# A change to a kernel

A Trainium2 kernel in raw Bass. Each change is traced through the code before it is run; then its result is given, and at the end why.

## The inputs

From the reference program:

~~~python
kernel_name = 'mk_lm_tower_d2_tok_ids512_r4_a0b03f'
~~~

The reference program's inputs, by name, type and shape:

~~~text
x: int32 [4, 512]
itok_BS_0_4999: int32 [4, 512]
fside_BS_numeric_value: float32 [4, 512]
mask_BS_i1_0: int32 [4, 512]
L0_tok_event_table: float32 [5000, 128]
L0_tok_value_table: float32 [1250, 128]
L0_tok_w1: float32 [1, 64]
L0_tok_b1: float32 [64]
L0_tok_w2: float32 [64, 128]
L0_tok_b2: float32 [128]
L0_attn_Wq: float32 [128, 128]
L0_attn_bq: float32 [128]
L0_attn_Wk: float32 [128, 128]
L0_attn_bk: float32 [128]
L0_attn_Wv: float32 [128, 128]
L0_attn_bv: float32 [128]
L0_attn_Wo: float32 [128, 128]
L0_attn_bo: float32 [128]
L0_ffn_Wq: float32 [128, 1024]
L0_ffn_bq: float32 [1024]
L0_ffn_keys: float32 [8, 2, 64, 64]
L0_ffn_w_down: float32 [4096, 128]
L0_ffn_w_up: float32 [4096, 128]
L1_attn_w_q: float32 [128, 512]
L1_attn_w_k: float32 [128, 512]
L1_attn_w_v: float32 [128, 512]
L1_attn_w_out: float32 [512, 128]
L1_attn_b_out: float32 [128]
L1_ffn_gate_weight: float32 [128, 16]
L1_ffn_w1: float32 [16, 128, 128]
L1_ffn_b1: float32 [16, 128]
L1_ffn_w2: float32 [16, 128, 128]
L1_ffn_b2: float32 [16, 128]
~~~

## The kernel

This version passes the check below. Parts that the changes do not touch are left out, as marked.

~~~python
import concourse.bass as bass
from concourse import mybir
from contextlib import ExitStack
# ... lines 4 to 11 stand in the diff
    B, S, D = 4, 512, 128
    TPB = S // P
    NT = B * TPB
    EPS = 1e-5
    HD = tok_w1.shape[0]
    H = 8
# ... lines 18 to 22 left out
    NK, TOP = 64, 8
    HK = H * TOP
    NU, NV = 128, 32
# ... lines 26 to 31 stand in the diff
    EMB = (0, 4, 5, 6)
    VD, VP = GP - 1, GP + 1
    LOGITS = (0, 1, 6)
    GATED = 9
    with ExitStack() as ctx:
        def sb(name, shape, dt=F32):
            return ctx.enter_context(nc.sbuf_tensor(name, shape, dt))
        def sem(name):
            return ctx.enter_context(nc.semaphore(name))
        bank = [ctx.enter_context(nc.psum_tensor(f"bank{i}", [P, 512], F32))[:, :] for i in range(2)]
# ... lines 42 to 47 stand in the diff
        mhalf = sb("mhalf", [P, TPB * H])
        phalf = sb("phalf", [P, TPB * H])
        def h_tile(t):
            return h[:, ds(t * D, D)]
        stats = sb("stats", [P, TPB, 6])
        mv = sb("mv", [P, TPB, 2])
        veps = sb("veps", [P, TPB])
        rstd = sb("rstd", [P, TPB])
        xn = sb("xn", [P, TPB, D])
        xnT = sb("xnT", [P, S])
# ... lines 58 to 67 left out
        wd_t = sb("wd", [P, NV * P])
        wu_t = sb("wu", [P, NV * D])
        wd = wd_t[:].rearrange("p (v u) -> p v u", v=NV)
# ... lines 71 to 74 left out
            def sb(self, name, shape, dt=F32):
                return self.stack.enter_context(nc.sbuf_tensor(name, shape, dt))
# ... lines 77 to 92 left out
        idx_v = sb("idx_v", [P, NT], I32)
        mask_i = sb("mask_i", [P, NT], I32)
        mask_f = sb("mask_f", [P, NT])
# ... lines 96 to 107 left out
        q4 = qkv0[:, :, 0:D].rearrange("p j (h d) -> p j h d", h=H)
        k4 = qkv0[:, :, D:2 * D].rearrange("p j (h d) -> p j h d", h=H)
        qa = q_aug[:].rearrange("p (j h) a -> p j h a", j=TPB)
# ... lines 111 to 157 stand in the diff
        wo1 = sD.sb("wo1", [P, H, D])
        wq1 = wd_t[:, 0:1024]
# ... lines 160 to 171 left out
        rmax = sE.sb("rmax", [P, 2, NT])
# ... lines 173 to 180 left out
        consts, v_zero = sem("consts_ready"), sem("v0_cleared")
# ... lines 182 to 186 left out
        class LN:
            def __init__(self, n):
                self.var = sem(n + "_var_ready")
                self.rstd = sem(n + "_rstd_ready")
                self.xn = sem(n + "_xn_ready")
                self.ps = sem(n + "_xnT_in_psum")
                self.sb = sem(n + "_xnT_in_sbuf")
        lnB, lnC, lnD, lnE = LN("lnB"), LN("lnC"), LN("lnD"), LN("lnE")
        class ATT:
            def __init__(self, n, mem, oT, group, scale):
                self.mem, self.oT, self.group, self.scale = mem, oT, group, scale
# ... lines 198 to 209 left out
                self.add = sem(n + "_h_added")
        a0, a1 = ATT("a0", mB, oT0, HPG, 1.0), ATT("a1", mD, oT1, 1, DH1 ** -0.5)
        qkv_ps, qkv_sb = sem("qkv_in_psum"), sem("qkv_in_sbuf")
        squares, dev_rdy, k_aug_rdy = sem("squares"), sem("q_centred"), sem("k_aug_ready")
        sig2, sigma, nf, enf, aug = sem("q_var"), sem("q_sigma"), sem("q_nf"), sem("q_exp_nf"), sem("aug_ready")
# ... lines 215 to 228 stand in the diff
        hid_ps, hid_sb, y_ps, y_add, b2_ps = sem("hid_in_psum"), sem("hid_ready"), sem("y_in_psum"), sem("y_added"), sem("b2_in_psum")
        seq_done = sem("sequence_done")
# ... lines 231 to 233 left out
        def _(sp):
# ... lines 235 to 253 left out
            sp.wait_ge(a0.add, B)
            sp.dma_start(vals_t[:, 0:1024], pk_wqT).then_inc(ld_pk, 16)
            sp.dma_start(vals_t[:, 1024:2048], pk_keys).then_inc(ld_pk, 16)
            sp.wait_ge(relu_rdy, NT * NV // IG)
# ... lines 258 to 260 left out
            sp.wait_ge(ffn_add, NT)
# ... lines 262 to 270 left out
        def _(pool):
# ... lines 272 to 276 left out
            nc.gpsimd.affine_select(out=ident[:], in_=ident[:], compare_op=ALU.not_equal, fill=1.0, base=0,
                                    pattern=[[-1, P]], channel_multiplier=1).then_inc(consts, 1)
            def gather(b):
                for t in range(b * TPB, (b + 1) * TPB):
                    for rows, idx, table in ((ev_rows, idx_e, event_table), (vv_rows, idx_v, value_table)):
                        nc.gpsimd.indirect_dma_start(
                            out=rows[:, t * D:(t + 1) * D], out_offset=None, in_=table,
                            in_offset=bass.IndirectOffsetOnAxis(ap=idx[:, t:t + 1].bitcast(U32), axis=0)).then_inc(gath[b], 16)
# ... lines 285 to 287 left out
            def rstd_step(ln, i, n):
                pool.wait_ge(ln.var, i + 1)
                nc.gpsimd.tensor_tensor(rstd[:, 0:n], veps[:, 0:n], mhalf[:, 0:n], ALU.pow).then_inc(ln.rstd, 1)
            def normalise(a, b):
                m = a.mem
                for s in range(UNITS):
# ... lines 294 to 296 left out
                    nc.gpsimd.tensor_tensor(m.en[:, s % 3, :], m.e[:, s % 3, :],
                                            m.rrec[:, s % 4:s % 4 + 1].to_broadcast([P, S]),
                                            ALU.mult).then_inc(a.nr, 1)
            def powers0(b):
                rstd_step(lnB, b, TPB)
                if isinstance(b, int) and b == 0:
# ... lines 303 to 308 left out
            with pool.Fori(0, B - 1) as b:
                normalise(a0, b)
# ... lines 311 to 359 stand in the diff
                rstd_step(lnD, b + 1, TPB)
            normalise(a1, B - 1)
            with pool.Fori(0, B) as b:
                rstd_step(lnE, b, TPB)
        @block.scalar
        def _(act):
            def copy_xnT(ln, i, n=S, src=None, dst=None):
                act.wait_ge(ln.ps, i + 1)
                nc.scalar.copy(xnT[:, 0:n] if dst is None else dst,
                               bank[7][:, 0:n]).then_inc(ln.sb, 1)
            def attention(a, b, next_ln=None):
# ... lines 371 to 385 left out
                def outT(g):
                    act.wait_ge(a.pv, b * UNITS + TPB * a.group * (g + 1))
                    nc.scalar.copy(a.oT[:, g, :], bank[4 + g % 2]).then_inc(a.ots, 1)
# ... lines 389 to 399 left out
            for b in range(B):
                nc.scalar.activation(tanhT[0:HD, b * S:(b + 1) * S], num_b[:, b * S:(b + 1) * S], ACT.Tanh,
                                     bias=b1c[:, 0:1], scale=w1c[:, 0:1]).then_inc(tanh_done, 1)
            def heads0(b):
# ... lines 404 to 411 left out
                nc.scalar.copy(k_st[:, :, :, 0, :].bitcast(F32R), k_aug[:].unsqueeze(2).to_broadcast([P, TPB * H, 2, AUG])).then_inc(st_hi, 1)
# ... lines 413 to 417 left out
                for n in range(H):
                    act.wait_ge(augT_ps, b * 2 * H + n + 1)
                    nc.scalar.copy(mB.kT[:, 0, n, :], bank[n % 4][:, :]).then_inc(augT_act, 1)
                    if n == 3:
                        act.wait_ge(nf, b + 1)
                        nc.scalar.activation(st0[:, 6], st0[:, 5], ACT.Exp, scale=-1.0).then_inc(enf, 1)
                act.wait_ge(aug, b + 1)
                nc.scalar.copy(q_st[:, :, 0:2, :].bitcast(F32R), q_aug[:].unsqueeze(2).to_broadcast([P, TPB * H, 2, AUG])).then_inc(st_hi, 1)
                for n in range(0, H, 2):
                    act.wait_ge(augT_ps, b * 2 * H + H + n + 1)
                    nc.scalar.copy(mB.qT[:, n, :], bank[n % 4][:, :]).then_inc(augT_act, 1)
            copy_xnT(lnB, 0)
            heads0(0)
            with act.Fori(0, B - 1) as b:
                attention(a0, b, lnB)
                heads0(b + 1)
            attention(a0, B - 1)
# ... lines 435 to 486 stand in the diff
                    if c >= 2:
                        act.wait_ge(vals_pool, t * VP + c)
# ... lines 489 to 519 stand in the diff
                    src = bank[n % 4][:, :]
                    if n < H:
                        nc.scalar.mul(mD.qT[:, n, :], src, a1.scale).then_inc(p1_hi, 1)
                    elif n < 2 * H:
                        nc.scalar.copy(mD.kT[:, 0, n - H, :], src).then_inc(p1_hi, 1)
                    else:
                        nc.scalar.copy(mD.v[:, n - 2 * H, :, 0:DH1],
                                       src.rearrange("p (h d) -> p h d", h=H)).then_inc(p1_hi, 1)
            copy_xnT(lnD, 0)
            heads1(0)
            with act.Fori(0, B - 1) as b:
# ... lines 531 to 533 left out
            for b in range(B):
                act.wait_ge(lnE.ps, b + 1)
                nc.scalar.copy(xnT[:], bank[7][:, :])
                nc.scalar.copy(xnT_all[:, b * S:(b + 1) * S], bank[7][:, :]).then_inc(lnE.sb, 1)
# ... lines 538 to 547 left out
            def keep_y0(e):
                act.wait_ge(y_ps, e + 1)
                nc.scalar.copy(y0[:, e, :], bank[2 + e % 2]).then_inc(y0_sb, 1)
            gelu(0, 0)
            act.wait_ge(affT_ps, 1)
            nc.scalar.copy(affT, bank[7][:, :]).then_inc(affT_sb, 1)
            for e in range(1, NE):
                gelu(0, e)
                keep_y0(e - 1)
                if e == GATED + 1:
                    act.wait_ge(gN_ps, 1)
                    nc.scalar.copy(gN, bank[6][:, :]).then_inc(gN_rdy, 1)
# ... lines 560 to 564 left out
        def _(dve):
            V = nc.vector
            def ln_stats(ln, first, n):
                for j in range(n):
                    V.bn_stats(stats[:, j, :], h_tile(first + j))
                dve.drain()
                for j in range(n):
                    V.bn_aggr(mv[:, j, :], stats[:, j, :])
                dve.drain()
                V.tensor_scalar(veps[:, 0:n], mv[:, 0:n, 1], EPS, None, ALU.add).then_inc(ln.var, 1)
            def ln_scale(ln, i, first, n):
                if ln is lnE and i:
                    dve.wait_ge(ln.ps, i)
                dve.wait_ge(ln.rstd, i + 1)
                for j in range(n):
                    last = V.tensor_scalar(xn[:, j, :], h_tile(first + j), mv[:, j, 0:1], rstd[:, j:j + 1],
                                           ALU.subtract, ALU.mult)
                last.then_inc(ln.xn, 1)
            def layer_norm(ln, i, first, n):
                ln_stats(ln, first, n)
                ln_scale(ln, i, first, n)
            def attention(a, b, next_ln=None):
# ... lines 587 to 596 left out
                def expT_lo(s):
                    hd, j = s // TPB, s % TPB
                    dve.wait_ge(a.hi, b * UNITS + s + 1)
                    part = m.eT[:, hd % 2, :, :, j * P:(j + 1) * P]
# ... lines 601 to 625 left out
            def embed(b):
                span = slice(b * S, (b + 1) * S)
# ... lines 628 to 636 left out
            def heads0(b, before=None):
# ... lines 638 to 680 left out
                V.tensor_tensor(st0[:, 5], st0[:, 3], st0[:, 4], ALU.mult).then_inc(nf, 1)
# ... lines 682 to 690 left out
                V.tensor_tensor(qa[:, :, :, 0:DH0], q4, wide(10), ALU.mult)
# ... lines 692 to 694 left out
                V.tensor_tensor(q_st[:, :, 2:4, :].bitcast(F32R), q_aug[:].unsqueeze(2).to_broadcast([P, TPB * H, 2, AUG]),
                                q_st[:, :, 0:2, :], ALU.subtract).then_inc(st_lo, 1)
# ... lines 697 to 700 left out
            layer_norm(lnB, 0, 0, TPB)
            heads0(0)
            with dve.Fori(0, B - 1) as b:
                attention(a0, b, lnB)
                heads0(b + 1, b)
            attention(a0, B - 1)
            residual(a0, B - 1)
# ... lines 708 to 723 stand in the diff
                dve.drain()
                V.tensor_tensor(pe_[:], b8[:], b8[:, :, 0:1].to_broadcast([P, H, TOP]),
                                ALU.subtract).then_inc(best, 1)
# ... lines 727 to 841 stand in the diff
                for n in range(2 * H + TPB):
                    if n == 2 * H and before is not None:
                        residual(a1, before)
                    dve.wait_ge(p1_hi, b * (2 * H + TPB) + n + 1)
                    src = bank[n % 4][:, :]
                    if n < H:
                        half = mD.qT[DH1:P, n, :]
                        V.scalar_tensor_tensor(half, src[DH1:P, :], a1.scale, half.bitcast(F32),
                                               ALU.mult, ALU.subtract).then_inc(p1_lo, 1)
                    elif n < 2 * H:
                        V.tensor_tensor(mD.kT[:, 1, n - H, :], src, mD.kT[:, 0, n - H, :].bitcast(F32),
                                        ALU.subtract).then_inc(p1_lo, 1)
                    else:
                        part = mD.v[:, n - 2 * H, :, :]
                        V.tensor_tensor(part[:, :, DH1:P], src.rearrange("p (h d) -> p h d", h=H),
                                        part[:, :, 0:DH1].bitcast(F32), ALU.subtract).then_inc(p1_lo, 1)
            layer_norm(lnD, 0, 0, TPB)
# ... lines 859 to 874 left out
            V.tensor_tensor(l3, l3, rmax[:, 0].unsqueeze(2).to_broadcast([P, NT, NE]),
                            ALU.subtract).then_inc(lg_exp_in, 1)
# ... lines 877 to 881 left out
            V.tensor_tensor(aff.rearrange("p j b e -> p (j b) e")[:, :, 0:NE], l3,
                            rmax[:, 1].unsqueeze(2).to_broadcast([P, NT, NE]), ALU.mult).then_inc(aff_rdy, 1)
            dve.wait_ge(affT_sb, 1)
            for r in range(CAP // 8):
                src = work if r else affT
# ... lines 887 to 928 left out
        def _(pe):
            mm, tp = nc.tensor.matmul, nc.tensor.transpose
            def transpose_xn(ln, i, n=TPB):
                pe.wait_ge(ln.xn, i + 1)
                for j in range(n):
                    last = tp(bank[7][:, j * P:(j + 1) * P], xn[:, j, :], ident[:])
                last.then_inc(ln.ps, 1)
# ... lines 936 to 967 left out
            def project(a, b, wo, bo):
                pe.wait_ge(a.ots, b * a.groups + a.groups)
                for j in range(TPB):
                    dst = bank[6][:, j * D:(j + 1) * D]
# ... lines 972 to 990 left out
            def heads0(b, before=None):
                pe.wait_ge(lnB.sb, b + 1)
                for j in range(TPB):
                    mm(bank[j][:, 0:3 * D], xnT[:, j * P:(j + 1) * P], wqkv0[:], start=True, stop=True).then_inc(qkv_ps, 1)
# ... lines 995 to 997 left out
                for n in range(2 * H):
# ... lines 999 to 1005 left out
                    for j in range(TPB):
                        row = j * H + n % H
                        src = q_st[:, row, :, :].rearrange("p q a -> p (q a)") if n >= H else \
# ... lines 1009 to 1016 left out
            with pe.Fori(0, B - 1) as b:
# ... lines 1018 to 1021 left out
            pe.wait_ge(bq_b, 1)
            pe.wait_ge(ld_pk, 48)
            for k, lhs in enumerate((wqT_s, bqb_s)):
                for q in range(2):
                    for n in range(H // 2):
                        hd = q * (H // 2) + n
                        last = mm(bank[2 * k + q][:, n * P:(n + 1) * P], lhs[:, hd, :], keys_s[:, hd, :],
                                  start=True, stop=True)
# ... lines 1030 to 1109 stand in the diff
                for part in range(2):
                    last = mm(bank[LOGITS[s % 3]][:, :], mD.qT[:, hd, j * P:(j + 1) * P], mD.kT[:, part, hd, :],
                              start=(part == 0), stop=(part == 1))
# ... lines 1113 to 1116 left out
            def heads1(b, before=None):
                pe.wait_ge(lnD.sb, b + 1)
                for n in range(2 * H + TPB):
                    if n == 2 * H and before is not None:
# ... lines 1121 to 1123 left out
                    if n < 2 * H:
                        w = (wq1, wk1)[n // H][:, (n % H) * P:(n % H + 1) * P]
                        last = mm(bank[n % 4][:, :], w, xnT[:], start=True, stop=True)
# ... lines 1127 to 1192 left out
def kernel(**inputs):
# ... lines 1194 to 1197 left out
    P, H, NK = 128, 8, 64
# ... lines 1199 to 1246 left out
~~~

## The check

Each version is built for the chip and then run in the instruction-level simulator with its race detector on. The run must end, and the outputs must be finite and agree with the reference within bounds. A version can fail by a data race, a semaphore race, a deadlock, NaN or inf, wrong values, a read of memory that it has not written, or a refusal by the build. The simulator fills memory that was never written with NaN and refuses most reads of bytes that still belong to an earlier tile.

## Change 1, to the kernel above

~~~diff
--- before.py
+++ after.py
@@ -4,8 +4,8 @@
 def tower(nc, x_idx, val_idx, num_rows, mask_idx, event_table, value_table, tok_w1, tok_b1, tok_w2b2,
           a0_wqkv, a0_bqkv, a0_wo, a0_bo, pk_wqT, pk_bq, pk_keys, pk_down, pk_up,
           a1_wq, a1_wk, a1_wv, a1_wo, a1_bo, moe_gate, moe_w1, moe_b1, moe_w2, moe_b2, out):
-    F32, BF16, F32R = mybir.dt.float32, mybir.dt.bfloat16, mybir.dt.float32r
-    I32, U32 = mybir.dt.int32, mybir.dt.uint32
+    F32, F16, F32R = mybir.dt.float32, mybir.dt.float16, mybir.dt.float32r
+    I32, U32, U16 = mybir.dt.int32, mybir.dt.uint32, mybir.dt.uint16
     ALU, ACT, AX = mybir.AluOpType, mybir.ActivationFunctionType, mybir.AxisListType
     ds = bass.ds
     P = 128
@@ -26,6 +26,9 @@
     HALF = P // 2
     GT = 16
     GP = HALF // GT
+    T2 = HALF // 2
+    P_UNIT = 1024.0
+    NG = NV // 4
     IG = 4
     NE, CAP = 16, S // 16 * 2
     EP = 32
@@ -42,6 +45,7 @@
         quad = ctx.enter_context(nc.psum_tensor("quad", [P, 4, 512], F32))
         bank += [quad[:, i, :] for i in range(4)]
         bank += [ctx.enter_context(nc.psum_tensor(f"bank{i}", [P, 512], F32))[:, :] for i in (6, 7)]
+        uvpT16 = bank[7].bitcast(F16)[:, 256:256 + 4 * P].rearrange("p (n t) -> p n t", n=4)
         h = sb("h", [P, NT * D])
         ident = sb("ident", [P, P])
         ones = sb("ones", [P, P])
@@ -111,47 +115,47 @@
         ka = k_aug[:].rearrange("p (j h) a -> p j h a", j=TPB)
         sB.close()
         sC = Scope()
-        relu_in = sC.sb("relu_in", [P, NV, P])
+        relu_in_t = sC.sb("relu_in", [P, 2, NV, P])
         vals_t = sC.sb("vals", [P, NV * P])
         vals = vals_t[:].rearrange("p (v t) -> p v t", v=NV)
-        one_u_t = sC.sb("one_u", [P, NU, HALF], BF16)
-        iota_u_t = sC.sb("iota_u", [P, NU, HALF], BF16)
-        one_u, iota_u = one_u_t[:], iota_u_t[:]
-        one_v = sC.sb("one_v", [P, NV, HALF], BF16)
-        w_v = sC.sb("w_v", [P, 3, 2, NV, HALF], BF16)
-        iota8 = sC.sb("iota8", [P, 1, TOP])
+        one_u = sC.sb("one_u", [P, T2, NU, 2], F16)
+        one_v = sC.sb("one_v", [P, T2, NV, 2], F16)
+        w_v = sC.sb("w_v", [P, T2, 2, 2, NV, 2], F16)
+        iota_u = sC.sb("iota_u", [P, NU, 2], F16)
+        iota8 = sC.sb("iota8", [P, TOP, HK], F16)
+        ident16 = sC.sb("ident16", [P, P], F16)
         wqT_s = vals_t[:, 0:1024].rearrange("p (h d) -> p h d", h=H)
         keys_s = vals_t[:, 1024:2048].rearrange("p (h n) -> p h n", h=H)
         bqb_s = vals_t[:, 2048:3072].rearrange("p (h t) -> p h t", h=H)
         keyw = sC.sb("keyw", [P, H * P])
-        keyb = sC.sb("keyb", [1, 2, H * P], F32R)
-        ones_r = sC.sb("ones_r", [1, P], F32R)
-        sc = sC.sb("sc", [P, H, 2, NK])
+        keyb = sC.sb("keyb", [P, H * P], F32R)
+        ones_r = sC.sb("ones_r", [P, P], F32R)
+        sc = sC.sb("sc", [P, 2, H, 2, NK])
         m8 = sC.sb("m8", [P, H, 2, TOP])
         i8 = sC.sb("i8", [P, H, 2, TOP], U32)
-        i8f = sC.sb("i8f", [P, H, TOP])
+        i8e = sC.sb("i8e", [P, 2, TOP, H, TOP], F16)
         g_sb = sC.sb("g_sb", [P, 3, GT * NV])
         pair_s = sC.sb("pair_s", [P, H, TOP, TOP])
         b8 = sC.sb("b8", [P, H, TOP])
-        bi = sC.sb("bi", [P, H, TOP], U32)
-        bab = sC.sb("bab", [P, 2, HK], U32)
-        ext = sC.sb("ext", [P, 2, HK, TOP])
-        ij = sC.sb("ij", [P, 2, HK])
-        jhi = sC.sb("jhi", [P, HK])
-        uvp = sC.sb("uvp", [P, 3, 2, HK])
+        bi = sC.sb("bi", [P, H, TOP], U16)
+        bab = sC.sb("bab", [P, 2, HK], U16)
+        ext = sC.sb("ext", [P, 2, TOP, HK], F16)
+        ij = sC.sb("ij", [P, 2, HK], F16)
+        jhi = sC.sb("jhi", [P, HK], F16)
+        uvp = sC.sb("uvp", [P, 4, 2, HK], F16)
+        p32 = sC.sb("p32", [P, HK])
         pe_ = sC.sb("pe_", [P, H, TOP])
         pz = sC.sb("pz", [P, 2, H])
-        uT = sC.sb("uT", [P, HALF], BF16)
-        vT = sC.sb("vT", [P, HALF], BF16)
-        pT = sC.sb("pT", [P, HALF])
-        pres = sC.sb("pres", [P, 2, HALF])
-        psp = sC.sb("psp", [P, 3, HALF], BF16)
+        uv = sC.sb("uv", [P, 2, 2, HALF], F16)
+        psp = sC.sb("psp", [P, 2, T2, 2, 2, 2], F16)
         sC.close()
-        def weigh_args(c, k, bank_copy):
+        def weigh_args(t, c, k, weights):
             tok = slice(c * GT + k * GT // 2, c * GT + (k + 1) * GT // 2)
             return (vals.rearrange("p v (q t) -> p v q t", q=2)[:, :, :, tok],
-                    relu_in[:].rearrange("p v (q t) -> p v q t", q=2)[:, :, :, tok],
-                    bank_copy.rearrange("p (t q v) -> p v q t", q=2, v=NV), ALU.mult)
+                    relu_in_t[:, t % 2].rearrange("p v (q t) -> p v q t", q=2)[:, :, :, tok],
+                    weights.rearrange("p (t q v) -> p v q t", q=2, v=NV), ALU.mult)
+        def xnT_tile(t):
+            return xnT[:, (t % TPB) * P:(t % TPB + 1) * P]
         sD = Scope()
         mD = AttentionMemory("a1", sD, 2)
         oT1 = sD.sb("oT1", [P, H, S])
@@ -215,14 +219,13 @@
         st_hi, st_lo, v0_hi, v0_lo = sem("stack_hi"), sem("stack_lo"), sem("v0_hi"), sem("v0_lo")
         augT_ps, augT_act, augT_dve = sem("augT_in_psum"), sem("augT_by_act"), sem("augT_by_dve")
         p1_ps, p1_hi, p1_lo = sem("proj1_in_psum"), sem("proj1_hi"), sem("proj1_lo")
-        bq_b, kw_ps, kw_sb = sem("bq_spread"), sem("keyw_in_psum"), sem("keyw_in_sbuf")
-        sc_ps, sc_sb, best, pexp, uvp_rdy = sem("scores_in_psum"), sem("scores_in_sbuf"), sem("best_ready"), sem("pexp"), sem("uvp_ready")
+        bq_b, kw_ps, kw_sb, kb_lo = sem("bq_spread"), sem("keyw_in_psum"), sem("keyw_in_sbuf"), sem("keyb_lo")
+        kb_zero = sem("keyb_cleared")
+        sc_ps, sc_sb, idx_rdy, i8e_rdy = sem("scores_in_psum"), sem("scores_in_sbuf"), sem("first_indices"), sem("indices_expanded")
+        best, pexp, uvp_rdy = sem("best_ready"), sem("pexp"), sem("uvp_ready")
         uvpT_ps, uvpT_sb, onehot = sem("uvpT_in_psum"), sem("uvpT_in_sbuf"), sem("onehot_ready")
-        g_cp, vals_pool = sem("g_copied"), sem("vals_by_pool")
-        kb_lo, xnT_in = sem("keyb_lo"), sem("xnT_for_inner")
-        i8f_rdy = sem("second_index_as_float")
-        place_rdy, ext_rdy, psp_rdy, w_second = sem("second_place_one_hot"), sem("second_index_picked"), sem("weight_parts_ready"), sem("second_half_weights")
-        g_ps, vals_rdy, in_ps, relu_rdy = sem("g_in_psum"), sem("vals_ready"), sem("inner_in_psum"), sem("relu_ready")
+        g_ps, g_cp, vals_rdy, vals_pool = sem("g_in_psum"), sem("g_copied"), sem("vals_ready"), sem("vals_by_pool")
+        in_ps, relu_rdy = sem("inner_in_psum"), sem("relu_ready")
         ffn_ps, ffn_add = sem("ffn_in_psum"), sem("ffn_added")
         lg_ps, lg_exp_in, lg_exp, aff_rdy = sem("gate_in_psum"), sem("gate_exp_in"), sem("gate_exp"), sem("aff_ready")
         affT_ps, affT_sb, gT_rdy, gN_ps, gN_rdy = sem("affT_in_psum"), sem("affT_in_sbuf"), sem("gT_ready"), sem("gN_in_psum"), sem("gN_ready")
@@ -311,49 +314,24 @@
                 powers0(b + 1)
             normalise(a0, B - 1)
             pool.wait_ge(a0.add, B)
-            nc.gpsimd.iota(iota_u, [[1, NU], [0, HALF]], base=0, channel_multiplier=0,
-                           allow_small_or_imprecise_dtypes=True).then_inc(consts, 1)
-            nc.gpsimd.iota(iota8[:], [[0, 1], [1, TOP]], base=0, channel_multiplier=0,
-                           allow_small_or_imprecise_dtypes=True).then_inc(consts, 1)
-            nc.gpsimd.memset(w_v[:], 0.0)
+            nc.gpsimd.iota(iota_u[:], [[1, NU], [0, 2]], base=0, channel_multiplier=0,
+                           allow_small_or_imprecise_dtypes=True)
+            nc.gpsimd.iota(iota8[:], [[1, TOP], [0, HK]], base=0, channel_multiplier=0,
+                           allow_small_or_imprecise_dtypes=True)
+            nc.gpsimd.tensor_copy(ident16[:], ident[:])
+            nc.gpsimd.memset(psp[:], 0.0)
             nc.gpsimd.memset(ones_r[:].bitcast(F32), 1.0).then_inc(consts, 1)
-            def pick_second(t):
-                pool.wait_ge(i8f_rdy, t + 1)
-                pool.wait_ge(place_rdy, t + 1)
-                nc.gpsimd.tensor_tensor(ext[:, 1].rearrange("p (h k) a -> p h k a", h=H),
-                                        ext[:, 1].rearrange("p (h k) a -> p h k a", h=H),
-                                        i8f[:].unsqueeze(2).to_broadcast([P, H, TOP, TOP]),
-                                        ALU.mult).then_inc(ext_rdy, 1)
-            def weights_second(t):
-                pool.drain()
-                pool.wait_ge(psp_rdy, t + 1)
-                for n in range(2):
-                    tok = slice(n * HALF // 2, (n + 1) * HALF // 2)
-                    for k in range(1, 3):
-                        last = nc.gpsimd.tensor_tensor(w_v[HALF:P, k, 1, :, tok], one_v[HALF:P, :, tok],
-                                                       psp[HALF:P, k, tok].unsqueeze(1).to_broadcast([HALF, NV, HALF // 2]),
-                                                       ALU.mult)
-                    last.then_inc(w_second, 1)
-                pool.drain()
             def weigh_second(t):
                 for n, (c, k, slot) in enumerate(((0, 0, 2), (0, 1, 0), (1, 1, 1), (2, 1, 0), (3, 1, 1))):
                     pool.wait_ge(g_cp, t * VP + n + 1)
-                    nc.gpsimd.tensor_tensor(*weigh_args(c, k, g_sb[:, slot, :])).then_inc(vals_pool, 1)
-            rstd_step(lnC, 0, 1)
-            rstd_step(lnC, 1, 1)
-            rstd_step(lnC, 2, 1)
-            pick_second(0)
-            weights_second(0)
-            with pool.Fori(0, NT - 3) as t:
+                    if n == 0:
+                        pool.wait_ge(relu_rdy, (t + 1) * NG)
+                    nc.gpsimd.tensor_tensor(*weigh_args(t, c, k, g_sb[:, slot, :])).then_inc(vals_pool, 1)
+            rstd_step(lnC, 0, TPB)
+            for t in range(NT):
                 weigh_second(t)
-                pick_second(t + 1)
-                rstd_step(lnC, t + 3, 1)
-                weights_second(t + 1)
-            for t in range(NT - 3, NT - 1):
-                weigh_second(t)
-                pick_second(t + 1)
-                weights_second(t + 1)
-            weigh_second(NT - 1)
+                if t % TPB == 0 and t // TPB + 1 < B:
+                    rstd_step(lnC, t // TPB + 1, TPB)
             rstd_step(lnD, 0, TPB)
             with pool.Fori(0, B - 1) as b:
                 normalise(a1, b)
@@ -435,52 +413,52 @@
             for n in range(2):
                 act.wait_ge(kw_ps, n + 1)
                 nc.scalar.copy(keyw[:, n * 512:(n + 1) * 512], bank[n][:, :]).then_inc(kw_sb, 1)
+            act.wait_ge(kb_zero, 1)
             for n in range(2):
                 act.wait_ge(kw_ps, n + 3)
-                nc.scalar.copy(keyb[:, 0, n * 512:(n + 1) * 512], bank[2 + n][0:1, :]).then_inc(kw_sb, 1)
-            def relu_inner(t):
-                if not (isinstance(t, int) and t == 0):
-                    act.wait_ge(vals_rdy, t * VD)
-                    act.wait_ge(vals_pool, t * VP)
-                for g in range(NV // IG):
-                    act.wait_ge(in_ps, t * (NV // IG) + g + 1)
-                    nc.scalar.activation(relu_in[:, IG * g:IG * g + IG, :],
+                nc.scalar.copy(keyb[0:1, n * 512:(n + 1) * 512], bank[2 + n][0:1, :]).then_inc(kw_sb, 1)
+            def copy_xnT_tile(t):
+                copy_xnT(lnC, t, P, dst=xnT_tile(t))
+            def copy_scores(t):
+                if t >= 2:
+                    act.wait_ge(idx_rdy, t - 1)
+                for q in range(2):
+                    act.wait_ge(sc_ps, t * 2 + q + 1)
+                    nc.scalar.copy(sc[:, t % 2, 4 * q:4 * q + 4].rearrange("p h a n -> p (h a n)"),
+                                   bank[q][:, :]).then_inc(sc_sb, 1)
+            def relu_inner(t, first, last):
+                if first == 0 and t >= 2:
+                    act.wait_ge(vals_rdy, (t - 1) * VD)
+                    act.wait_ge(vals_pool, (t - 1) * VP)
+                for g in range(first, last):
+                    act.wait_ge(in_ps, t * NG + g + 1)
+                    nc.scalar.activation(relu_in_t[:, t % 2, IG * g:IG * g + IG, :],
                                          bank[g % 2][:, :].rearrange("p (v t) -> p v t", v=IG),
-                                         ACT.Relu).then_inc(relu_rdy, 1)
+                                         ACT.Relu, scale=1.0 / P_UNIT).then_inc(relu_rdy, 1)
+            def expand_indices(t):
+                act.wait_ge(idx_rdy, t + 1)
+                if t:
+                    act.wait_ge(uvp_rdy, t)
+                for s in range(2):
+                    last = nc.scalar.copy(i8e[:, s], i8[:, :, s, :].rearrange("p h a -> p a h")
+                                          .unsqueeze(3).to_broadcast([P, TOP, H, TOP]))
+                last.then_inc(i8e_rdy, 1)
             def softmax_exp(t):
                 act.wait_ge(best, t + 1)
                 nc.scalar.activation(pe_[:], pe_[:], ACT.Exp).then_inc(pexp, 1)
-            def xnT_for_inner(t):
-                if not (isinstance(t, int) and t == 0):
-                    act.wait_ge(in_ps, t * (NV // IG))
-                nc.scalar.copy(xnT[:, 0:P], xnT[:, P:2 * P]).then_inc(xnT_in, 1)
-            def copy_xnT_tile(t):
-                copy_xnT(lnC, t, P, dst=xnT[:, P:2 * P])
             def copy_uvpT(t):
                 act.wait_ge(uvpT_ps, t + 1)
-                for dst, c in ((uT, 1), (vT, 2), (pT, 3)):
-                    for q in range(2):
-                        last = nc.scalar.copy(dst[q * HALF:(q + 1) * HALF, :],
-                                              bank[7][q * HALF:(q + 1) * HALF,
-                                                      c * P + q * HALF:c * P + (q + 1) * HALF])
+                if t >= 2:
+                    act.wait_ge(onehot, (t - 1) * GP)
                 for q in range(2):
                     rows = slice(q * HALF, (q + 1) * HALF)
-                    last = nc.scalar.copy(psp[rows, 0], bank[7][rows, 3 * P + q * HALF:3 * P + (q + 1) * HALF])
+                    src = uvpT16[rows, :, q * HALF:(q + 1) * HALF]
+                    nc.scalar.copy(uv[rows, t % 2], src[:, 0:2])
+                    last = nc.scalar.copy(psp[rows, t % 2, :, :, q, :].rearrange("p t k a -> p k t a"),
+                                          src[:, 2:4].rearrange("p k (t a) -> p k t a", a=2))
                 last.then_inc(uvpT_sb, 1)
-            def copy_scores(t):
-                if not (isinstance(t, int) and t == 0):
-                    act.wait_ge(best, t)
-                for q in range(2):
-                    act.wait_ge(sc_ps, t * 2 + q + 1)
-                    nc.scalar.copy(sc[:, 4 * q:4 * q + 4].rearrange("p h a n -> p (h a n)"),
-                                   bank[q][:, :]).then_inc(sc_sb, 1)
-            def second_index(t):
-                act.wait_ge(best, t + 1)
-                if not (isinstance(t, int) and t == 0):
-                    act.wait_ge(ext_rdy, t)
-                nc.scalar.copy(i8f[:], i8[:, :, 1, :]).then_inc(i8f_rdy, 1)
-            def copy_weights(t):
-                for c in range(GP):
+            def copy_weights(t, first, last):
+                for c in range(first, last):
                     act.wait_ge(g_ps, t * GP + c + 1)
                     if c == 0:
                         nc.scalar.copy(g_sb[:, 2, :], quad[:, 0, :]).then_inc(g_cp, 1)
@@ -489,31 +467,35 @@
                     nc.scalar.copy(g_sb[:, c % 2, :], quad[:, 2 * (c % 2) + 1, :]).then_inc(g_cp, 1)
             copy_xnT_tile(0)
             copy_scores(0)
-            act.drain()
-            xnT_for_inner(0)
-            relu_inner(0)
             copy_xnT_tile(1)
+            copy_scores(1)
+            relu_inner(0, 0, NG)
+            expand_indices(0)
             softmax_exp(0)
-            second_index(0)
-            copy_scores(1)
             copy_uvpT(0)
-            act.drain()
-            xnT_for_inner(1)
-            with act.Fori(0, NT - 2) as t:
-                copy_weights(t)
-                copy_xnT_tile(t + 2)
-                softmax_exp(t + 1)
-                second_index(t + 1)
-                copy_scores(t + 2)
-                copy_uvpT(t + 1)
-                relu_inner(t + 1)
-                xnT_for_inner(t + 2)
-            copy_weights(NT - 2)
-            softmax_exp(NT - 1)
-            second_index(NT - 1)
-            copy_uvpT(NT - 1)
-            relu_inner(NT - 1)
-            copy_weights(NT - 1)
+            copy_xnT_tile(2)
+            copy_scores(2)
+            expand_indices(1)
+            softmax_exp(1)
+            copy_uvpT(1)
+            for t in range(NT):
+                copy_weights(t, 0, 2)
+                if t + 3 < NT:
+                    copy_xnT_tile(t + 3)
+                    copy_scores(t + 3)
+                copy_weights(t, 2, GP)
+                if t + 1 < NT:
+                    relu_inner(t + 1, 0, 2)
+                if t + 2 < NT:
+                    expand_indices(t + 2)
+                if t + 1 < NT:
+                    relu_inner(t + 1, 2, 4)
+                if t + 2 < NT:
+                    softmax_exp(t + 2)
+                if t + 1 < NT:
+                    relu_inner(t + 1, 4, NG)
+                if t + 2 < NT:
+                    copy_uvpT(t + 2)
             def heads1(b):
                 for n in range(2 * H + TPB):
                     act.wait_ge(p1_ps, b * (2 * H + TPB) + n + 1)
@@ -708,16 +690,22 @@
             dve.drain()
             dve.wait_ge(ld_pk, 48)
             V.tensor_copy(bqb_s, bq_s[:].unsqueeze(2).to_broadcast([P, H, P])).then_inc(bq_b, 1)
-            def half_max():
+            def half_max(t):
+                dve.wait_ge(sc_sb, 2 * t + 2)
                 for n in range(2 * H):
-                    V.max(m8[:, n // 2, n % 2, :], sc[:, n // 2, n % 2, :])
-                dve.drain()
-            def half_index(q):
+                    V.max(m8[:, n // 2, n % 2, :], sc[:, t % 2, n // 2, n % 2, :])
+                dve.drain()
+            def half_index(t, q):
+                if q == 0 and t:
+                    dve.wait_ge(i8e_rdy, t)
                 for n in range(q * H, q * H + H):
-                    V.max_index(i8[:, n // 2, n % 2, :], m8[:, n // 2, n % 2, :], sc[:, n // 2, n % 2, :])
+                    last = V.max_index(i8[:, n // 2, n % 2, :], m8[:, n // 2, n % 2, :], sc[:, t % 2, n // 2, n % 2, :])
+                if q:
+                    last.then_inc(idx_rdy, 1)
             def pair_scores():
                 V.tensor_tensor(pair_s[:], m8[:, :, 0, :].unsqueeze(3).to_broadcast([P, H, TOP, TOP]),
                                 m8[:, :, 1, :].unsqueeze(2).to_broadcast([P, H, TOP, TOP]), ALU.add)
+                dve.drain()
             def pair_best():
                 for n in range(H):
                     V.max(b8[:, n, :], pair_s[:, n].rearrange("p a b -> p (a b)"))
@@ -727,115 +715,101 @@
                 for n in range(H):
                     V.max_index(bi[:, n, :], b8[:, n, :], pair_s[:, n].rearrange("p a b -> p (a b)"))
                 dve.drain()
-            def expert_numbers(t, ln_tile=None):
-                if ln_tile is not None:
-                    V.bn_stats(stats[:, 0, :], h_tile(ln_tile))
+            def expert_numbers(t):
+                both = [P, 2, HK]
                 flat = bi[:].rearrange("p h k -> p (h k)")
                 V.tensor_scalar(bab[:, 1], flat, TOP - 1, None, ALU.bitwise_and)
                 V.tensor_scalar(bab[:, 0], flat, 3, None, ALU.logical_shift_right)
                 dve.wait_ge(pexp, t + 1)
                 V.tensor_reduce(pz[:, 0], pe_[:], AX.X, ALU.add)
                 dve.drain()
-                for s in (1, 0):
-                    last = V.tensor_tensor(ext[:, s], bab[:, s].unsqueeze(2).to_broadcast([P, HK, TOP]),
-                                           iota8[:].to_broadcast([P, HK, TOP]), ALU.is_equal)
-                    if s:
-                        last.then_inc(place_rdy, 1)
+                V.tensor_tensor(ext[:], bab[:].unsqueeze(2).to_broadcast([P, 2, TOP, HK]),
+                                iota8[:].unsqueeze(1).to_broadcast([P, 2, TOP, HK]), ALU.is_equal)
                 V.reciprocal(pz[:, 1], pz[:, 0])
-                if ln_tile is not None:
-                    V.bn_aggr(mv[:, 0, :], stats[:, 0, :])
-                dve.drain()
-                if ln_tile is not None:
-                    V.tensor_scalar(veps[:, 0:1], mv[:, 0:1, 1], EPS, None, ALU.add).then_inc(lnC.var, 1)
-                V.tensor_tensor(ext[:, 0].rearrange("p (h k) a -> p h k a", h=H),
-                                ext[:, 0].rearrange("p (h k) a -> p h k a", h=H),
-                                i8[:, :, 0, :].unsqueeze(2).to_broadcast([P, H, TOP, TOP]), ALU.mult)
-                V.tensor_tensor(uvp[:, 2].rearrange("p q (h k) -> p q h k", h=H),
-                                pe_[:].unsqueeze(1).to_broadcast([P, 2, H, TOP]),
-                                pz[:, 1].unsqueeze(1).unsqueeze(3).to_broadcast([P, 2, H, TOP]), ALU.mult)
-                dve.drain()
-                V.tensor_reduce(ij[:, 0], ext[:, 0], AX.X, ALU.add)
-                dve.wait_ge(ext_rdy, t + 1)
-                V.tensor_reduce(ij[:, 1], ext[:, 1], AX.X, ALU.add)
+                dve.drain()
+                dve.wait_ge(i8e_rdy, t + 1)
+                V.tensor_tensor(ext[:], ext[:], i8e[:].rearrange("p s a h k -> p s a (h k)"), ALU.mult)
+                V.scalar_tensor_tensor(p32[:].rearrange("p (h k) -> p h k", h=H), pe_[:], P_UNIT,
+                                       pz[:, 1].unsqueeze(2).to_broadcast([P, H, TOP]), ALU.mult, ALU.mult)
+                dve.drain()
+                V.tensor_tensor(ext[:, :, 0:4], ext[:, :, 0:4], ext[:, :, 4:8], ALU.add)
+                if t:
+                    dve.wait_ge(uvpT_ps, t)
+                V.tensor_copy(uvp[:, 2], p32[:].unsqueeze(1).to_broadcast(both))
+                dve.drain()
+                V.tensor_tensor(ext[:, :, 0:2], ext[:, :, 0:2], ext[:, :, 2:4], ALU.add)
+                V.tensor_tensor(uvp[:, 3], p32[:].unsqueeze(1).to_broadcast(both), uvp[:, 2], ALU.subtract)
+                dve.drain()
+                V.tensor_tensor(ij[:], ext[:, :, 0], ext[:, :, 1], ALU.add)
                 dve.drain()
                 V.tensor_scalar(jhi[:], ij[:, 1], float(NV), None, ALU.is_ge)
                 dve.drain()
-                both = [P, 2, HK]
                 V.scalar_tensor_tensor(uvp[:, 0], ij[:, 0:1].to_broadcast(both), 2.0,
                                        jhi[:].unsqueeze(1).to_broadcast(both), ALU.mult, ALU.add)
-                if not (isinstance(t, int) and t == NT - 1):
-                    dve.wait_ge(sc_sb, 2 * (t + 2))
                 V.scalar_tensor_tensor(uvp[:, 1], jhi[:].unsqueeze(1).to_broadcast(both), -float(NV),
                                        ij[:, 1:2].to_broadcast(both), ALU.mult, ALU.add).then_inc(uvp_rdy, 1)
-            def one_hots(t, meanwhile=None):
-                if not (isinstance(t, int) and t == NT - 1):
-                    half_max()
+            def token_pairs(row, n, values):
+                return row.rearrange("p (t a) -> p t a", a=2).unsqueeze(2).to_broadcast([P, n, values, 2])
+            def one_hots(t):
                 dve.wait_ge(uvpT_sb, t + 1)
-                V.tensor_tensor(pres[:, 0], pT[:], psp[:, 0], ALU.subtract)
-                dve.drain()
-                V.tensor_copy(psp[:, 1], pres[:, 0])
-                dve.drain()
-                V.tensor_tensor(psp[:, 2], pres[:, 0], psp[:, 1], ALU.subtract)
-                V.tensor_tensor(one_v[:], iota_u[:, 0:NV, :], vT[:].unsqueeze(1).to_broadcast([P, NV, HALF]),
-                                ALU.is_equal).then_inc(psp_rdy, 1)
-                if meanwhile is not None:
-                    meanwhile()
-                dve.drain()
-                for k in range(3):
-                    for q in range(2 if k == 0 else 1):
-                        rows = slice(q * HALF, (q + 1) * HALF)
-                        V.tensor_tensor(w_v[rows, k, q], one_v[rows],
-                                        psp[rows, k].unsqueeze(1).to_broadcast([HALF, NV, HALF]), ALU.mult)
+                V.tensor_tensor(one_v[:], iota_u[:, 0:NV].unsqueeze(1).to_broadcast([P, T2, NV, 2]),
+                                token_pairs(uv[:, t % 2, 1], T2, NV), ALU.is_equal)
+                dve.drain()
+                V.tensor_tensor(w_v[:].rearrange("p t k q v a -> p t (k q) v a"),
+                                one_v[:].unsqueeze(2).to_broadcast([P, T2, 4, NV, 2]),
+                                psp[:, t % 2].rearrange("p t k q a -> p t (k q) a").unsqueeze(3).to_broadcast([P, T2, 4, NV, 2]),
+                                ALU.mult)
+                n = GT // 2
                 for c in range(GP):
-                    tok = slice(c * GT, (c + 1) * GT)
-                    V.tensor_tensor(one_u[:, :, tok], iota_u[:, :, tok],
-                                    uT[:, tok].unsqueeze(1).to_broadcast([P, NU, GT]),
+                    V.tensor_tensor(one_u[:, c * n:(c + 1) * n], iota_u[:].unsqueeze(1).to_broadcast([P, n, NU, 2]),
+                                    token_pairs(uv[:, t % 2, 0, c * GT:(c + 1) * GT], n, NU),
                                     ALU.is_equal).then_inc(onehot, 1)
             def weigh(t, c):
                 dve.wait_ge(g_ps, t * GP + c + 1)
                 if c == 1:
-                    dve.wait_ge(relu_rdy, (t + 1) * (NV // IG))
-                V.tensor_tensor(*weigh_args(c, 0, quad[:, 2 * (c % 2), :])).then_inc(vals_rdy, 1)
+                    dve.wait_ge(relu_rdy, (t + 1) * NG)
+                V.tensor_tensor(*weigh_args(t, c, 0, quad[:, 2 * (c % 2), :])).then_inc(vals_rdy, 1)
             def ffn_residual(t):
                 dve.wait_ge(ffn_ps, t + 1)
                 V.tensor_tensor(h_tile(t), h_tile(t), bank[6][:, 0:D], ALU.add).then_inc(ffn_add, 1)
+            V.memset(keyb[:].bitcast(F32), 0.0).then_inc(kb_zero, 1)
             for n in range(2):
                 dve.wait_ge(kw_sb, n + 3)
-                part = keyb[:, :, n * 512:(n + 1) * 512]
-                V.tensor_tensor(part[:, 1], bank[2 + n][0:1, :], part[:, 0].bitcast(F32), ALU.subtract).then_inc(kb_lo, 1)
-            dve.wait_ge(consts, 4)
-            layer_norm(lnC, 0, 0, 1)
-            dve.wait_ge(sc_sb, 2)
-            ln_stats(lnC, 1, 1)
-            ln_scale(lnC, 1, 1, 1)
-            half_max()
-            half_index(0)
-            half_index(1)
-            pair_scores()
-            dve.drain()
-            pair_best()
-            expert_numbers(0, 2)
-            one_hots(0, lambda: ln_scale(lnC, 2, 2, 1))
-            def spread_and_best(t, ln_tile=None):
+                cols = slice(n * 512, (n + 1) * 512)
+                V.tensor_tensor(keyb[32:33, cols], bank[2 + n][0:1, :], keyb[0:1, cols].bitcast(F32),
+                                ALU.subtract).then_inc(kb_lo, 1)
+            layer_norm(lnC, 0, 0, TPB)
+            dve.wait_ge(consts, 2)
+            for t in range(2):
+                half_max(t)
+                half_index(t, 0)
+                half_index(t, 1)
+                pair_scores()
+                pair_best()
+                expert_numbers(t)
+            for t in range(NT):
+                one_hots(t)
+                if t:
+                    ffn_residual(t - 1)
+                ahead = t + 2 < NT
+                if t % TPB == 0 and t // TPB + 1 < B:
+                    ln_stats(lnC, t + TPB, TPB)
+                if ahead:
+                    half_max(t + 2)
                 weigh(t, 1)
-                half_index(0)
+                if ahead:
+                    half_index(t + 2, 0)
                 weigh(t, 2)
-                half_index(1)
-                pair_scores()
+                if ahead:
+                    half_index(t + 2, 1)
+                    pair_scores()
                 weigh(t, 3)
-                dve.drain()
-                pair_best()
-                expert_numbers(t + 1, ln_tile)
-            with dve.Fori(0, NT - 3) as t:
-                spread_and_best(t, t + 3)
-                one_hots(t + 1, lambda: ln_scale(lnC, t + 3, t + 3, 1))
-                ffn_residual(t)
-            for t in range(NT - 3, NT - 1):
-                spread_and_best(t)
-                one_hots(t + 1)
-                ffn_residual(t)
-            for c in range(1, GP):
-                weigh(NT - 1, c)
+                if ahead:
+                    pair_best()
+                    expert_numbers(t + 2)
+                if t % TPB == 0 and t // TPB + 1 < B:
+                    dve.wait_ge(lnC.ps, t + TPB)
+                    ln_scale(lnC, t // TPB + 1, t + TPB, TPB)
             ffn_residual(NT - 1)
             dve.drain()
             def heads1(b, before=None):
@@ -1030,80 +1004,82 @@
                     last.then_inc(kw_ps, 1)
             pe.wait_ge(kw_sb, 4)
             pe.wait_ge(kb_lo, 2)
-            pe.wait_ge(consts, 4)
+            pe.wait_ge(consts, 2)
             pe.wait_ge(ld_exp, 32)
-            def scores(t):
+            def scores(t, inner_done):
+                pe.wait_ge(lnC.xn, t // TPB + 1)
+                if t >= 2:
+                    pe.wait_ge(uvpT_sb, t - 1)
+                tp(bank[7][:, 0:P], xn[:, t % TPB, :], ident[:]).then_inc(lnC.ps, 1)
                 pe.wait_ge(lnC.sb, t + 1)
-                if not (isinstance(t, int) and t == 0):
-                    pe.wait_ge(relu_rdy, NV // IG if isinstance(t, int) and t == 1 else (t - 1) * (NV // IG))
+                if inner_done:
+                    pe.wait_ge(relu_rdy, inner_done * NG)
+                elif t:
+                    pe.wait_ge(sc_sb, 2 * t)
                 for q in range(2):
                     span = slice(q * 512, (q + 1) * 512)
-                    mm(bank[q][:, :], xnT[:, P:2 * P], keyw[:, span], start=True, stop=False)
-                    mm(bank[q][:, :], ones_r[:], keyb[:, 0, span], start=False, stop=False)
-                    mm(bank[q][:, :], ones_r[:], keyb[:, 1, span], start=False, stop=True).then_inc(sc_ps, 1)
+                    mm(bank[q][:, :], xnT_tile(t), keyw[:, span], start=True, stop=False)
+                    mm(bank[q][:, :], ones_r[:], keyb[:, span], start=False, stop=True).then_inc(sc_ps, 1)
             def transpose_uvp(t):
                 pe.wait_ge(uvp_rdy, t + 1)
-                for n in range(3):
-                    last = tp(bank[7][:, (n + 1) * P:(n + 2) * P], uvp[:, n].rearrange("p q k -> p (q k)"), ident[:])
+                if t:
+                    pe.wait_ge(uvpT_sb, t)
+                for n in range(4):
+                    last = tp(uvpT16[:, n], uvp[:, n].rearrange("p q k -> p (q k)"), ident16[:])
                 last.then_inc(uvpT_ps, 1)
             def inner(t, newest):
-                pe.wait_ge(xnT_in, t + 1)
-                for g in range(NV // IG):
-                    if newest is None:
-                        pe.wait_ge(relu_rdy, t * (NV // IG) + g - 1)
-                    elif g < 2:
+                for g in range(NG):
+                    if newest is not None and g < 2:
                         pe.wait_ge(sc_sb, newest * 2 + g + 1)
                     else:
-                        pe.wait_ge(relu_rdy, t * (NV // IG) + g - 1)
+                        pe.wait_ge(relu_rdy, t * NG + g - 1)
                     for q in range(IG):
-                        last = mm(bank[g % 2][:, q * P:(q + 1) * P], wd[:, IG * g + q, :], xnT[:, 0:P],
+                        last = mm(bank[g % 2][:, q * P:(q + 1) * P], wd[:, IG * g + q, :], xnT_tile(t),
                                   start=True, stop=True)
                     last.then_inc(in_ps, 1)
-            def spread(t):
-                for c in range(GP):
+            def spread(t, first, last):
+                for c in range(first, last):
                     pe.wait_ge(onehot, t * GP + c + 1)
-                    if c % 2 == 0:
-                        pe.wait_ge(w_second, 2 * t + c // 2 + 1)
+                    if c < 2 and t:
+                        pe.wait_ge(g_cp, t * VP)
+                        pe.wait_ge(vals_rdy, t * VD)
                     if c >= 2:
                         pe.wait_ge(g_cp, t * VP + c)
-                    if c >= 3:
-                        pe.wait_ge(vals_rdy, t * VD + c - 2)
+                    if c == 3:
+                        pe.wait_ge(vals_rdy, t * VD + 1)
                     for i in range(GT):
                         half_pair = GT // 2
-                        out_cols = slice(i % half_pair * 2 * NV, (i % half_pair + 1) * 2 * NV)
-                        for k in range(3):
-                            last = mm(quad[:, 2 * (c % 2) + i // half_pair, out_cols], one_u[:, :, c * GT + i],
-                                      w_v[:, k, :, :, c * GT + i].rearrange("p q v -> p (q v)"),
-                                      start=(k == 0), stop=(k == 2))
-                    last.then_inc(g_ps, 1)
-            def combine(t, between=None):
+                        cols = slice(i % half_pair * 2 * NV, (i % half_pair + 1) * 2 * NV)
+                        pair = c * GT + i
+                        for k in range(2):
+                            made = mm(quad[:, 2 * (c % 2) + i // half_pair, cols], one_u[:, pair // 2, :, pair % 2],
+                                      w_v[:, pair // 2, k, :, :, pair % 2].rearrange("p q v -> p (q v)"),
+                                      start=(k == 0), stop=(k == 1))
+                    made.then_inc(g_ps, 1)
+            def combine(t):
                 pe.wait_ge(vals_rdy, (t + 1) * VD)
                 pe.wait_ge(vals_pool, (t + 1) * VP)
+                if t:
+                    pe.wait_ge(ffn_add, t)
                 for v in range(NV):
-                    if v == 3 * NV // 4 and between is not None:
-                        between()
                     last = mm(bank[6][:, 0:D], vals[:, v, :], wu[:, v, :], start=(v == 0), stop=(v == NV - 1))
                 last.then_inc(ffn_ps, 1)
-            def next_scores(t):
-                if not (isinstance(t, int) and t == 1):
-                    pe.wait_ge(uvpT_sb, t - 1)
-                transpose_xn(lnC, t, 1)
-                scores(t)
-            transpose_xn(lnC, 0, 1)
-            scores(0)
-            inner(0, 0)
-            next_scores(1)
+            scores(0, 0)
+            scores(1, 0)
+            inner(0, 1)
             transpose_uvp(0)
-            with pe.Fori(0, NT - 2) as t:
-                spread(t)
-                next_scores(t + 2)
-                combine(t, lambda: transpose_uvp(t + 1))
-                inner(t + 1, t + 2)
-            spread(NT - 2)
-            combine(NT - 2, lambda: transpose_uvp(NT - 1))
-            inner(NT - 1, None)
-            spread(NT - 1)
-            combine(NT - 1)
+            scores(2, 1)
+            transpose_uvp(1)
+            for t in range(NT):
+                spread(t, 0, 2)
+                if t + 3 < NT:
+                    scores(t + 3, t + 1)
+                spread(t, 2, GP)
+                if t + 1 < NT:
+                    inner(t + 1, t + 3 if t + 3 < NT else None)
+                combine(t)
+                if t + 2 < NT:
+                    transpose_uvp(t + 2)
             pe.wait_ge(ld_a1, 64)
             def logits1(s):
                 hd, j = s // TPB, s % TPB
~~~

### Trace

1. Hunks in order.
- H1: BF16 gives way to F16; U16 is added.
- H2: T2=32, P_UNIT=1024, NG=8 (HALF=64, GP=4, VD=3, VP=5).
- H3: `uvpT16`, an F16 view of bank[7], elements 256..767, which is bytes 512..1535.
- H4: scope sC re-laid: `relu_in` and `sc` doubled, F16 one-hots, `keyb` [P,1024], new `i8e`, `p32`, `uv`, `ident16`; `xnT_tile`.
- H5: semaphores added: `kb_zero`, `idx_rdy`, `i8e_rdy`; five removed, one renamed.
- H6 (Pool): the constants raise `consts` once; `weigh_second` waits on `relu_rdy`; `rstd_step` runs per batch.
- H7, H8 (ACT): new helpers, unrolled order.
- H9, H10 (DVE): `keyb` memset, `keyb[32:33]` subtract, index extraction, one-hots, unrolled order.
- H11 (PE): `scores`, F16 transposes, split `spread`.

2. `consts`. Old waits were 4, with four increments: `affine_select`, two iotas, `ones_r`. Now two remain, and the waits are 2. Does the single increment cover the iotas, `ident16` and `psp`? It sits on the last Pool instruction; the Trainium skill, GPSIMD Engine Reference, has each core working its own 16 partitions, finishing its share of one instruction before the next. Whether the detector accepts that is open, though the old code leaned on it for `memset(w_v)`. `psp` is next written in `copy_uvpT(0)`, behind `uvpT_ps`, which PE raises after `pe.wait_ge(consts, 2)`.

3. SBUF. Per partition: `relu_in` +16384, `iota_u` -15872, `w_v` 24576→16384, `sc` +4096, `keyb` 8192→4096, `ext` -2048, `i8e` +2048, `iota8` +992. The net is a shrink of several KiB, so space does not bite.

4. `keyb`. DVE `V.memset(keyb...).then_inc(kb_zero, 1)`, ACT `wait_ge(kb_zero, 1)` before writing row 0, DVE `wait_ge(kw_sb, n + 3)` before row 32. `ones_r` is all ones, so the matmul sums rows 0 and 32 plus zeros. Is the subtract legal? Its inputs `bank[2 + n][0:1]` and `keyb[0:1]` both start at partition 0, only one is SBUF, and the output starts at partition 32, a quadrant start. Does the memset meet older users of those bytes? DVE passed `residual(a0, B - 1)`, `dve.drain()` and `ld_pk` 48 first.

5. Bank 7. `scores(t)` writes bytes 0..511; `transpose_uvp` writes 512..1535. Same bank, so every pair of a PE write and an ACT read needs ordering.
- `scores(1)` transpose against ACT `copy_xnT_tile(0)`: PE waited `lnC.sb` 1 inside `scores(0)`.
- `transpose_uvp(0)` against `copy_xnT_tile(1)`: `lnC.sb` 2 waited in `scores(1)`.
- `scores(2)` against `copy_uvpT(0)`: `uvpT_sb` ≥ 1.
- `transpose_uvp(1)`: `uvpT_sb` ≥ 1 and `lnC.sb` 3 already seen.
- Loop t=0: `scores(3)` waits `uvpT_sb` 2, the latest copy. t=5: `scores(8)` waits 7, covering `copy_uvpT(6)`, and `transpose_uvp(7)` waits 7 after `lnC.sb` 9.
- t=13: `transpose_uvp(15)` waits 15.
The later `lnD` transpose follows `onehot`, which follows `uvpT_sb` 16. F16 transposes start at byte 512 with unit step and 128 elements, the aligned-pair form the Trainium skill, PSUM — Partial Sum Buffer, gives as landing correctly.

6. Banks 0/1. PE order: scores0, scores1 (`sc_sb` 2), inner0 (`sc_sb` 3, 4), scores2 (`relu_rdy` 8), then scores3 (`relu_rdy` 8), inner1. Does `scores(3)` overwrite banks that `copy_scores(2)` still reads? Its own wait does not cover that, but `uvpT_sb` 2 and `lnC.sb` 4 come from ACT instructions after `copy_scores(2)`; the PSUM page calls the ScalarE queue strict FIFO, and PE also passed `uvp_rdy` 2 meanwhile. At t=1, `scores(4, 2)` waits `relu_rdy` 16, after `copy_scores(3)`. At t=13, `inner(14, None)` g=0 waits 111, covering group 6 in bank 0; g=1 waits 112.

7. `xn`, `xnT`, `rstd`. `ln_scale` for batch 1 at t=0 waits `lnC.ps` 4, the transpose in `scores(3)`, which PE issues after `spread(0,0,2)` and before the `spread(0,2,4)` that `weigh(0,3)` needs: no cycle. `scores(4)` waits `lnC.xn` 2. `copy_xnT_tile(t+3)` overwrites the slot of tile t-1; `inner(t-1)` ran on PE before the transpose that raises `lnC.ps`. Pool `rstd_step(lnC,1)` waits `lnC.var` 2, raised early in DVE t=0, and `ln_scale` 0 lies several drains earlier. `mv` is rewritten only at t=4, after `ln_scale` at t=0.

8. Index chain. `i8` rewrite waits `i8e_rdy` t; `i8e` rewrite waits `uvp_rdy` t; `sc` slot rewrite waits `idx_rdy` t-1; `uvp` rewrite waits `uvpT_ps` t; `uv`/`psp` slot rewrite waits `onehot` (t-1)·4, the last `one_u` of tile t-2. A drain lies before each same-engine read in `expert_numbers`. `half_max(t+1)` rewrites `m8` after drains. `one_hots(0)` follows `expert_numbers(1)` on disjoint tiles.

9. `w_v`, `one_u` rewrite in `one_hots(t)`: DVE passed `g_ps` (t-1)·4+4 in `weigh(t-1,3)`. `one_v` is rewritten after a drain-separated gap. The `w_v` write is followed by `onehot` increments on later DVE instructions, the pattern the old code had.

10. `quad`, `g_sb`, `vals`. `spread(t)` c<2 waits `g_cp` 5t and `vals_rdy` 3t, all readers of tile t-1. c=2 waits 5t+2 (both c=0 copies), c=3 waits 5t+3 and `vals_rdy` 3t+1. Is `vals` rewritten while `combine(t-1)` reads? Writers wait `g_ps`/`g_cp` of tile t: `g_ps` is raised by matmuls after `combine(t-1)`, `g_cp` by ACT copies that wait `g_ps`; the Trainium skill, TensorE: Matmul & The Clock Gate, has matmuls completing in order. `g_sb` slots 2 and 0 of tile t are rewritten after `g_ps`, which follows `combine(t-1)`'s `vals_pool` 5t. `relu_in` slot rewrite waits for tile t-2's weighs. Bank 6: `combine(t)` waits `ffn_add` t.

11. Cycles. ACT t=0 `copy_scores(3)` waits `idx_rdy` 2, from the prologue. `copy_weights(0,2,4)` waits `vals_pool` 2, needing `relu_rdy` 8 from the prologue. `expand_indices(2)` needs `half_index(2,1)`, after `weigh(0,2)`, needing `g_ps` 3, which precedes `inner(1)`. `softmax_exp(2)` needs `weigh(0,3)`; `combine(0)` follows `inner(1)`, which needs `relu_inner(1,4,8)` after `softmax_exp(2)`; `best` 3 does not depend on `combine(0)`. `one_hots(1)` waits `uvpT_sb` 2, then `ffn_ps` 1. Every wait is reachable.

12. Values. `ext[s,a,hk]` times `i8e[s,a,h,k]` = `i8[h,s,a]` picks the index; values ≤127 are exact in F16. `psp` keeps the off-half q zero from the memset. The weight ×1024 in hi+lo F16 cancels against `scale=1.0 / P_UNIT` inside the ReLU. Token layout t·2+a matches `pair // 2`, `pair % 2`. Builder handling of U16 `max_index`, five-dimensional patterns and F16 adds is not printed.

13. Weighing. No certain fault was found. Possible ones: a refusal over an operand form, then a same-engine ordering complaint. The riskiest access is the shared bank 7, closed by `pe.wait_ge(uvpT_sb, t - 1)` in `scores`. The version should pass.

Verdict before the run: it passes the check (chance of passing: 62 in 100).

### Result

The version passed the check. It also gave the right result on a Trainium2 chip.

## Why change 1 passed

A near version failed with a data race:

~~~text
PsumBankConflict: PSUM bank conflict (core 0): PE WRITE(bank7) and the earlier Activation READ(bank7) both use PSUM bank 7, partitions 0-31, and nothing orders them: the earlier instruction is Activation instruction #397 and engine PE is only synchronized with Activation instructions through #395.
Prior Instruction I-1533 : ACT TensorCopy out=[dt.float16@psp_set+256:[[512, 64], [4, 2], [8, 32], [1, 2]]] in=[dt.float16@bank7_set+512:[[1024, 64], [128, 2], [1, 64]]] 
[cut]
~~~

From that version to this one:

~~~diff
--- before.py
+++ after.py
@@ -473,7 +473,7 @@
             expand_indices(0)
             softmax_exp(0)
+            copy_uvpT(0)
             copy_xnT_tile(2)
             copy_scores(2)
-            copy_uvpT(0)
             expand_indices(1)
             softmax_exp(1)
@@ -1009,6 +1009,6 @@
             def scores(t, inner_done):
                 pe.wait_ge(lnC.xn, t // TPB + 1)
-                if t:
-                    pe.wait_ge(lnC.sb, t)
+                if t >= 2:
+                    pe.wait_ge(uvpT_sb, t - 1)
                 tp(bank[7][:, 0:P], xn[:, t % TPB, :], ident[:]).then_inc(lnC.ps, 1)
                 pe.wait_ge(lnC.sb, t + 1)
~~~

The tightest place is PSUM bank 7, which now holds two things: the `xn` transpose in `bank[7][:, 0:P]` (bytes 0..511) and `uvpT16` (bytes 512..1535). The rule comes from the Trainium skill, PSUM — Partial Sum Buffer: two engines in one bank and quadrant collide even on disjoint columns, so a semaphore must order them. The message applies the same rule.

In the near version the transpose in `scores(t)` waited, besides `lnC.xn`, only on `lnC.sb` ≥ t, which covers `copy_xnT_tile(t-1)` but not a `copy_uvpT` issued after it. The message names an ACT copy into `psp` from bank7+512, instruction #397, with PE synchronized only through #395; `psp_set+256` points at slot 1. The PE write is not printed. It is likely the transpose in `scores(3)`: `lnC.sb` 3 comes from `copy_xnT_tile(2)`, and `copy_uvpT(1)` follows it.

Here `if t >= 2: pe.wait_ge(uvpT_sb, t - 1)` makes `scores(3)` wait for 2, which is `copy_uvpT(1)`. The dropped `lnC.sb` wait is still covered by `pe.wait_ge(lnC.sb, t + 1)` in the previous `scores`. The other hunk is its partner: `scores(2)` now needs `uvpT_sb` 1, so `copy_uvpT(0)` must precede `copy_xnT_tile(2)`, which waits on that transpose. The old order with the new wait would form a cycle (not run).

The trace in hindsight. The deciding step was 5: it ordered each bank 7 write against the ACT copies, and step 13 named `pe.wait_ge(uvpT_sb, t - 1)`, the line the near version lacked. Three statements are off, and none changes the verdict. Step 1 counts `i8e_rdy` both as added and as the rename; six old semaphores go and three new ones come. Step 7 says `mv` is rewritten only at t=4, but `ln_stats` rewrites it at t=0, 4 and 8, each time after the previous `ln_scale`. Step 9's drain-separated gap for `one_v` does not exist between `one_hots(14)` and `one_hots(15)`, where `ahead` is false; there the order comes from `onehot` and the `g_ps` waits in `weigh`. Step 2 counted the `consts` increments from printed lines only, and step 4 leans on `residual`, whose body is left out; the `dve.drain()` after it is printed. The run settles step 2's doubt over the single Pool increment and step 12's doubts over U16 `max_index`, five-dimensional patterns and F16 adds: the build and detector accepted them, and the chip run gave the right result.

To carry over. When a change packs a second tensor into a PSUM bank or reorders a software pipeline around one, list every PE write to that bank and check that its wait covers the latest ACT or DVE read of any columns of it. Then check that the reader's queue order lets the new wait be met.
